# A change to a kernel

A Trainium2 kernel in raw Bass. Each change is traced through the code before it is run; then its result is given, and at the end why.

## The inputs

From the reference program:

~~~python
kernel_name = 'mk_gnn_preln_d2_gnn_r64_76b543'
~~~

The reference program's inputs, by name, type and shape:

~~~text
x: float32 [50000, 256]
src: int32 [12500]
dst: int32 [12500]
edge_attr_16: float32 [12500, 16]
edge_attr_4: float32 [12500, 4]
L0_gnn_W: float32 [256, 256]
L0_gnn_b: float32 [256]
L1_gnn_W_up0: float32 [64, 64]
L1_gnn_W_up1: float32 [64, 64]
L1_gnn_M1: float32 [16, 64]
L1_gnn_M2: float32 [64, 64]
L1_gnn_M3: float32 [64, 64]
L1_gnn_M4: float32 [64, 256]
L1_gnn_W_lin0: float32 [64, 64]
L1_gnn_W_lin1: float32 [64, 64]
L1_gnn_Wsc0: float32 [64, 64]
L1_gnn_Wsc1: float32 [64, 64]
L1_gnn_Wc0: float32 [64, 5]
L1_gnn_Wc1: float32 [64, 4]
L1_gnn_WB0: float32 [64, 64]
L1_gnn_WB1: float32 [64, 64]
L1_gnn_gamma0: float32 [64]
L1_gnn_beta0: float32 [64]
L1_gnn_gamma1: float32 [64]
~~~

## The kernel

This version passes the check below. Parts that the changes do not touch are left out, as marked.

~~~python
from contextlib import ExitStack
import concourse.bass as bass
from concourse import mybir
ALU = mybir.AluOpType
ACT = mybir.ActivationFunctionType
F32 = mybir.dt.float32
BF16 = mybir.dt.bfloat16
F16 = mybir.dt.float16
I32 = mybir.dt.int32
P = 128
N = 50000
E = 12500
D = 256
C = 64
R = 16
J = 4
NG = P * J
G = -(-N // NG)
TAIL = N - (G - 1) * NG
TAILP = TAIL // J
T = -(-E // P)
T += T % 2
S = T // 2
LASTP = E - (P - 1) * T
PAD = T - LASTP
ROW = D + 1
TRASH = N
MSG_ROWS = -(-(N + 2 * P) // P)
ZERO_ROWS = 8
CLEAR_ROWS = 2
EPS = 1e-5
INV3 = 3.0 ** -0.5
XS = 8
NOWHERE = 1 << 20
assert TAIL == TAILP * J and 0 < LASTP < T and S * CLEAR_ROWS < MSG_ROWS and (MSG_ROWS - S * CLEAR_ROWS) % ZERO_ROWS
class Step:
    def __init__(self, b, u, k, n, unroll, looped=False):
        self.b, self.u, self.k, self.n, self.unroll, self.looped = b, u, k, n, unroll, looped
    def at(self, d=0):
        return self.b * self.unroll + (self.u - d)
    def live(self, d=0):
        assert not self.looped or self.k >= d, "more steps have to come before the loop"
        return 0 <= self.k - d < self.n
    def slot(self, d, m):
        return (self.u - d) % m
    def uses(self, d, m):
        return self.b * (self.unroll // m) + (self.u - d) // m + 1
def run(eng, n, skew, body, first=2, unroll=4):
    hi = n // unroll - (1 if n % unroll == 0 else 0)
    for s in range(first * unroll):
        body(Step(s // unroll, s % unroll, s, n, unroll))
    with eng.Fori(first, hi, 1) as b:
        for u in range(unroll):
            body(Step(b, u, first * unroll + u, n, unroll, looped=True))
    for s in range(hi * unroll, n + skew):
        body(Step(s // unroll, s % unroll, s, n, unroll))
def run_groups(eng, skew, body):
    run(eng, G, skew, body, first=1, unroll=XS)
class Signal:
    def __init__(self, sem, base=0):
        self.sem, self.base = sem, base
def done(eng, sem, s, d=0, per=1):
    if s.live(d):
        eng.wait_ge(sem.sem, s.at(d) * per + (per + sem.base))
def landed(eng, slots, s, d=0, dmas=1):
    if s.live(d):
        one = slots[s.slot(d, len(slots))]
        eng.wait_ge(one.sem, s.uses(d, len(slots)) * (16 * dmas) + one.base)
def all_landed(eng, slots, n, dmas=1):
    for i, one in enumerate(slots):
        eng.wait_ge(one.sem, 16 * dmas * len(range(i, n, len(slots))) + one.base)
def reused(slots, n, count):
    return [Signal(one.sem, one.base + 16 * len(range(i, n, len(slots)))) for i, one in enumerate(slots)][:count]
class Chain:
    def __init__(self, eng, sem, per=0, i=0, marked=0):
        self.eng, self.sem, self.base, self.per, self.k = eng, sem.sem, i * per + sem.base, per, marked
    def mark(self, instruction):
        self.k += 1
        instruction.then_inc(self.sem, 1)
    def wait(self):
        self.eng.wait_ge(self.sem, self.base + self.k)
    def __call__(self, instruction):
        self.mark(instruction)
        self.wait()
    def end(self):
        assert self.k == self.per, self.k
def build(nc, x, src, dst, ea16, ea4, W, b, Wup0, Wup1, M1, M2, M3, M4, Wlin0, Wlin1, Wsc0, Wsc1,
          Wc0, Wc1, WB0, WB1, gamma0, beta0, gamma1, out):
    with ExitStack() as ctx:
        def sb(name, shape, dt=F32):
            return ctx.enter_context(nc.sbuf_tensor(name, shape, dt))
        def sem(name):
            return ctx.enter_context(nc.semaphore(name))
        def sems(name, n):
            return [Signal(sem(f"{name}{i}")) for i in range(n)]
        def named(prefix, names):
            return {n: Signal(sem(f"{prefix}_{n}")) for n in names.split()}
        def after(signals, names):
            return {n: Signal(signals[n].sem, signals[n].base + S) for n in names.split()}
        def dram(name, shape, dt=F32):
            return nc.dram_tensor(name, shape, dt, kind="Internal").ap()
# ... lines 102 to 104 left out
        tpw_tab = dram("tpw_tab", [S, P, 2 * D])
        edge_o = dram("edge_o", [S, P, 2 * D])
        edge_x = dram("edge_x", [S, P, 2 * ROW])
        ident = sb("ident", [P, P])
        later = sb("later", [P, 2, 2 * P])
        ones = sb("ones", [P, P])
        ones_bf = sb("ones_bf", [3, P], BF16)
        eps_col = sb("eps_col", [P, 1])
        iota_h = sb("iota_h", [P, G * J], F16)
        trash_i = sb("trash_i", [P, 2], I32)
        trash = sb("trash", [P, 2])
        pair_i = sb("pair_i", [P, T], I32)
        pair_no = sb("pair_no", [P, T])
        valid = sb("valid", [P, T])
        vm1 = sb("vm1", [P, T])
        node_ok = sb("node_ok", [P, G * J])
        zeros = sb("zeros", [P, ZERO_ROWS * ROW])
        w_sb = sb("w_sb", [P, 2, D])
        b_f = sb("b_f", [3, 3, D])
        b_bf = sb("b_bf", [3, 3, D], BF16)
        b3 = sb("b3", [3, 2 * D], BF16)
        bias_f = sb("bias_f", [3, 3, C])
        bias_bf = sb("bias_bf", [3, 3, C], BF16)
        bias3 = sb("bias3", [3, C], BF16)
        up_w = sb("up_w", [P, 2, P])
        lin_w = sb("lin_w", [P, 2, P])
        sc_w = sb("sc_w", [P, 2, P])
        wb_w = sb("wb_w", [P, 2, P])
        fin_w = sb("fin_w", [P, 2, P])
        m_sb = sb("m_sb", [P, 3, P])
        m4_sb = sb("m4_sb", [P, 4 * C])
        sc_twice = sb("sc_twice", [P, 2, C])
        cw = sb("cw", [P, 9 * C])
        poly = sb("poly", [P, 4, 2, C])
        poly_vv = sb("poly_vv", [P, 1, C])
        g_b = sb("g_b", [P, 3, C])
        idx3 = sb("idx3", [P, 3, T], I32)
        src_c = sb("src_c", [P, T])
        dst_c = sb("dst_c", [P, T])
        src_f = sb("src_f", [P, T])
        dst_f = sb("dst_f", [P, T])
        src_delta = sb("src_delta", [P, T])
        dst_delta = sb("dst_delta", [P, T])
        int_a = sb("int_a", [P, T], I32)
        int_b = sb("int_b", [P, T], I32)
# ... lines 150 to 165 left out
        big = sb("big", [P, XS, J * ROW])
        hb = sb("hb", [P, 2, J, D])
        ht = sb("ht", [P, 4, 4 * P])
# ... lines 169 to 213 left out
        bias = sb("bias", [P, C])
        bank = [ctx.enter_context(nc.psum_tensor(f"bank{i}", [P, 512], F32)) for i in range(8)]
# ... lines 216 to 220 left out
        f_rows = [hb[:, a // 2, a % 2 * 2:a % 2 * 2 + 2, :] for a in range(4)]
        def xj(t, slot, width):
            return t[:, slot, 0:J * width].rearrange("p (j d) -> p j d", j=J)
        def by_component(rows):
            return rows.rearrange("p (c x) -> p x c", x=3)
        def groups(table):
            return (table[0:(G - 1) * NG, :].rearrange("(g p j) d -> g p (j d)", p=P, j=J),
                    table[(G - 1) * NG:N, :].rearrange("(p j) d -> p (j d)", j=J))
        x_groups, out_groups, x1_groups = groups(x), groups(out), groups(x1_tab)
        def group(table, s, d=0):
            return (table[1], TAILP) if s.k - d == G - 1 else (table[0][s.at(d)], P)
        def pair(t, s, d=0):
            return t[:, bass.ds(s.at(d) * 2, 2)]
        def rows_of(index):
            return bass.IndirectOffsetOnAxis(ap=index, axis=0)
# ... lines 236 to 254 left out
        loads += [(cw[:, 0:5 * C], Wc0.rearrange("c k -> (c k)").partition_broadcast(P)),
                  (cw[:, 5 * C:9 * C], Wc1.rearrange("c k -> (c k)").partition_broadcast(P))]
        loads += [(g_b[:, i, :], w.partition_broadcast(P)) for i, w in enumerate((gamma0, beta0, gamma1))]
        LOADED, MLP_LOADED = 16 * len(loads), 16 * len(mlp_loads)
        EDGES_LOADED = 16 * len(edge_loads)
        LATER_CLEARS = (MSG_ROWS - S * CLEAR_ROWS) // ZERO_ROWS
        CLEARED = 16 * (S + 2)
        pre = named("pre", "dve_chain consts edges mlp inputs prepared b3 cleared cleared_later deg root dinv dinv_out")
        cnt = named("cnt", "rbf onehot counted turned0 act0 layer1 act1 layer2 act2 layer3 act3 layer4 weights")
        tpw_out = sems("tpw_out", 2)
        p1 = named("p1", "chain_a chain_b chain_m chain_n stats1 root1 norm1 relu1 turned ht xw x1 stats2 root2 norm2 "
                         "relu2 gram idx dinv_got")
        x_in, x1_out, claim_out, dinv_in = sems("x_in", XS), sems("x1_out", 2), sems("claim_out", 1), sems("dinv_in", 2)
        e1 = named("e1", "idx own others chain_a chain_b chain_c eq sidx coef stats root norm relu turned ht xw v "
                         "merged add")
        e1_got, e1_out = sems("e1_got", 4), sems("e1_out", 1)
        e2 = named("e2", "differences chain_m weighted up gram message")
        e2 |= after(e1, "idx own others eq sidx stats root norm relu turned ht merged add")
        e2_got, e2_out, tp_in = sems("e2_got", 4), sems("e2_out", 1), sems("tp_in", 2)
        e3 = named("e3", "chain_p lead m_turned mt a_done a b b_turned bt o_done o summed")
        e3 |= after(e2, "idx stats root norm relu turned ht")
        e3_got, eo_out, ex_out = sems("e3_got", 4), sems("eo_out", 2), sems("ex_out", 4)
        fs = named("fs", "chain grams grams_end products z sums var root weights")
        p2 = named("p2", "relu0 chain_p chain_a chain_b stats root norm relu turned ht y out")
        y_in, y_out = reused(x_in, G, XS), sems("y_out", 2)
        f = named("f", "chain idx rows")
        f_in, f_out = reused(y_in, G, 4), sems("f_out", 4)
        for chain, per in (("chain_a", 1), ("chain_b", 1), ("chain_c", 3)):
            e2[chain] = Signal(e1[chain].sem, S * per)
            e3[chain] = Signal(e1[chain].sem, 2 * S * per)
        n_consts = []
        waited = {nc.gpsimd.engine: sem("waited_pool"), nc.tensor.engine: sem("waited_pe"),
                  nc.vector.engine: sem("waited_dve")}
        def settle(eng):
            eng.sem_inc(waited[eng.engine], 1)
        block = ctx.enter_context(nc.Block())
        @block.gpsimd
        def _(pool):
            g = nc.gpsimd
            n = [0]
            def const(instruction, wait=False):
                n[0] += 1
                instruction.then_inc(pre["consts"].sem, 1)
                if wait:
                    pool.wait_ge(pre["consts"].sem, n[0])
            const(g.memset(ident[:], 0.0), wait=True)
            const(g.affine_select(out=ident[:], in_=ident[:], compare_op=ALU.not_equal, fill=1.0, base=0,
                                  pattern=[[-1, P]], channel_multiplier=1))
            const(g.memset(later[:, 0, :], 1.0))
            const(g.memset(later[:, 1, 0:P], 0.0))
            const(g.memset(later[:, 1, P:2 * P], 1.0), wait=True)
            for a in range(2):
                v = later[:, a, a * P:(a + 1) * P]
                const(g.affine_select(out=v, in_=v, compare_op=ALU.is_gt, fill=0.0, base=0, pattern=[[1, P]],
                                      channel_multiplier=-1))
            const(g.memset(valid[:], 1.0))
            const(g.memset(node_ok[:], 1.0), wait=True)
            const(g.affine_select(out=valid[:], in_=valid[:], compare_op=ALU.is_gt, fill=0.0, base=E,
                                  pattern=[[-1, T]], channel_multiplier=-T))
# ... lines 314 to 329 left out
            def rbf_step(s):
                if s.live():
                    if s.k == 0:
                        pool.wait_ge(pre["consts"].sem, n_consts[1])
                        pool.wait_ge(pre["edges"].sem, EDGES_LOADED)
                    done(pool, cnt["turned0"], s, 2)
                    settle(pool)
                    g.tensor_copy(rbf[:, s.slot(0, 2), :, 0:R],
                                  ea16_sb[:, bass.ds(s.at() * (2 * R), 2 * R)].rearrange("p (a r) -> p a r", a=2)
                                  ).then_inc(cnt["rbf"].sem, 1)
            run(pool, S, 0, rbf_step)
            m = msg_tab.rearrange("(p r) d -> p (r d)", p=P)
            def clear_step(s):
                if s.live():
                    done(pool, p1["stats1"], s, 0)
                    pool.dma_start(m[:, bass.ds(s.at() * (ZERO_ROWS * ROW) + S * CLEAR_ROWS * ROW, ZERO_ROWS * ROW)],
                                   zeros[:]).then_inc(pre["cleared_later"].sem, 16)
            run(pool, LATER_CLEARS, 0, clear_step)
            def claim_step(s):
# ... lines 349 to 369 left out
                if s.live(1):
                    landed(pool, dinv_in, s, 1, dmas=2)
                    settle(pool)
                    g.tensor_copy(dinv_edge[:, bass.ds(s.at(1), 1), :],
                                  got[:, s.slot(1, 2), :].unsqueeze(1)).then_inc(p1["dinv_got"].sem, 1)
            run(pool, T, 1, claim_step)
            def gather(sm, got_sems, s, which, sources, free):
# ... lines 377 to 388 left out
            def scatter_add(sm, out_sems, s, d, table):
                if s.live(d):
                    done(pool, sm["add"], s, d)
                    done(pool, sm["sidx"], s, d)
                    landed(pool, out_sems, s, d + 1, dmas=2)
                    settle(pool)
                    for i in range(2):
                        pool.indirect_dma_start(table, rows_of(sidx[:, s.slot(d, 4), i:i + 1]),
                                                addb[:, s.slot(d, 4), i, :], None,
                                                compute_op=ALU.add).then_inc(out_sems[0].sem, 16)
            def e1_step(s):
                if s.live():
                    gather(e1, e1_got, s, 1, [(xg, x)], lambda s: done(pool, e1["relu"], s, 4))
                if s.k == 4:
                    all_landed(pool, x1_out, G)
                scatter_add(e1, e1_out, s, 4, x1_tab)
            pool.wait_ge(p1["x1"].sem, 2 * G)
            run(pool, S, 4, e1_step)
            all_landed(pool, e1_out, S, dmas=2)
            def e2_step(s):
                if s.live():
                    gather(e2, e2_got, s, 2, [(xg, x1_tab)], lambda s: done(pool, e2["weighted"], s, 4))
                scatter_add(e2, e2_out, s, 5, msg_tab)
# ... lines 412 to 414 left out
            def e3_free(s):
                done(pool, e3["relu"], s, 4)
                landed(pool, ex_out, s, 4)
                done(pool, e3["lead"], s, 4)
                done(pool, e3["m_turned"], s, 4)
                settle(pool)
            def e3_step(s):
                if s.live():
                    gather(e3, e3_got, s, 1, [(xg, x1_tab), (msg_in, msg_tab)], e3_free)
            run(pool, S, 0, e3_step)
            def p2_step(s):
                if s.live():
                    a = s.slot(0, 2)
                    one = Chain(pool, p2["chain_p"], 2, s.at())
                    done(pool, p2["norm"], s, 0)
                    done(pool, p2["turned"], s, 2, per=2)
                    settle(pool)
                    one(g.tensor_tensor(centered[:, a], xj(big, s.slot(0, XS), ROW)[:, :, 0:C],
                                        mv[:, 0, a, :, 0:1].to_broadcast([P, J, C]), ALU.subtract))
                    settle(pool)
                    one(g.tensor_scalar(centered[:, a], centered[:, a], 0.0, None, ALU.max))
                    g.tensor_tensor(hb[:, a, :, 0:C], centered[:, a],
                                    rs[:, 0, a, 0, :].unsqueeze(2).to_broadcast([P, J, C]), ALU.mult
                                    ).then_inc(p2["relu0"].sem, 1)
                    one.end()
            run_groups(pool, 0, p2_step)
            def f_step(s):
                if s.live():
                    a = s.slot(0, 4)
                    landed(pool, f_out, s, 4, dmas=2)
                    settle(pool)
                    g.tensor_copy(idx_e[:, a, :], pair(final_idx, s)).then_inc(f["idx"].sem, 1)
                if s.live(1):
                    done(pool, f["idx"], s, 1)
                    done(pool, f["rows"], s, 1)
                    settle(pool)
                    if s.k == 1:
                        all_landed(pool, y_out, G)
                    for i in range(2):
                        pool.indirect_dma_start(out, rows_of(idx_e[:, s.slot(1, 4), i:i + 1]),
                                                f_rows[s.slot(1, 4)][:, i, :], None, bounds_check=N - 1,
                                                oob_is_err=False).then_inc(f_out[s.slot(1, 4)].sem, 16)
            pool.wait_ge(e3["lead"].sem, S)
            run(pool, S, 1, f_step)
            all_landed(pool, f_out, S, dmas=2)
        @block.sync
        def _(sp):
# ... lines 462 to 471 left out
            def tpw_step(s):
                if s.live(4):
                    done(sp, cnt["weights"], s, 4)
                    sp.dma_start(tpw_tab[s.at(4)], tpb[:, s.slot(4, 2)].rearrange("p a k c -> p (a k c)")
                                 ).then_inc(tpw_out[s.slot(4, 2)].sem, 16)
                if s.live():
                    n = CLEAR_ROWS * ROW
                    sp.dma_start(m[:, bass.ds(s.at() * n, n)], zeros[:, 0:n]).then_inc(pre["cleared"].sem, 16)
            run(sp, S, 4, tpw_step)
            def p1_step(s):
                if s.live():
                    done(sp, p1["x1"], s, XS, per=2)
                    rows, n = group(x_groups, s)
                    sp.dma_start(big[0:n, s.slot(0, XS), 0:J * D], rows).then_inc(x_in[s.slot(0, XS)].sem, 16)
                if s.live(4):
                    done(sp, p1["x1"], s, 4, per=2)
                    rows, n = group(x1_groups, s, 4)
                    sp.dma_start(rows, x1b[0:n, s.slot(4, 2), :]).then_inc(x1_out[s.slot(4, 2)].sem, 16)
            run_groups(sp, 4, p1_step)
            all_landed(sp, tpw_out, S)
            def tp_step(s):
                if s.live():
                    done(sp, e2["message"], s, 2)
                    sp.dma_start(tpb[:, s.slot(0, 2)].rearrange("p a k c -> p (a k c)"),
                                 tpw_tab[s.at()]).then_inc(tp_in[s.slot(0, 2)].sem, 16)
            run(sp, S, 0, tp_step)
            def e3_step(s):
                if s.live():
                    landed(sp, e3_got, s, 0, dmas=4)
                    sp.dma_start(edge_x[s.at()], xg[:, s.slot(0, 4)].rearrange("p a d -> p (a d)")
                                 ).then_inc(ex_out[s.slot(0, 4)].sem, 16)
                if s.live(4):
                    done(sp, e3["o"], s, 4)
                    sp.dma_start(edge_o[s.at(4)].rearrange("p (a d) -> p a d", a=2),
                                 osb[:, s.slot(4, 2), :, D:2 * D]).then_inc(eo_out[s.slot(4, 2)].sem, 16)
            run(sp, S, 4, e3_step)
            def p2_step(s):
                if s.k == 0:
                    all_landed(sp, ex_out, S)
                if s.k == 4:
                    for name in ("relu", "m_turned", "lead"):
                        sp.wait_ge(e3[name].sem, e3[name].base + S)
                if s.live():
                    done(sp, p2["out"], s, XS, per=2)
                    rows, n = group(x1_groups, s)
                    sp.dma_start(big[0:n, s.slot(0, XS), :], rows).then_inc(y_in[s.slot(0, XS)].sem, 16)
                if s.live(4):
                    done(sp, p2["out"], s, 4, per=2)
                    rows, n = group(out_groups, s, 4)
                    sp.dma_start(rows, x1b[0:n, s.slot(4, 2), 0:J * D]).then_inc(y_out[s.slot(4, 2)].sem, 16)
            run_groups(sp, 4, p2_step)
            all_landed(sp, eo_out, S)
            def f_step(s):
                if s.live():
                    a = s.slot(0, 4)
                    done(sp, f["rows"], s, 4)
                    sp.dma_start(big[:, a, 0:2 * D], edge_o[s.at()]).then_inc(f_in[a].sem, 16)
                    sp.dma_start(big[:, a, 2 * D:2 * D + 2 * ROW], edge_x[s.at()]).then_inc(f_in[a].sem, 16)
            run(sp, S, 0, f_step)
            all_landed(sp, y_out, G)
        @block.tensor
        def _(pe):
# ... lines 534 to 572 left out
            def add_product(gram, n, a, b):
                half = n % 2 * C
                return mm(gram[half:half + C, 0:b.shape[-1]], a, b, start=False, stop=False)
            def turn_group(sm, s):
                done(pe, sm["relu1" if sm is p1 else "relu"], s, 2)
                if sm is p2:
                    done(pe, p2["relu0"], s, 2)
                for q in range(2):
                    if s.live(3):
                        pe.wait_ge(sm["ht"].sem, s.at(3) * 2 + q + 1)
                    for j in range(2):
                        for k in range(2):
                            last = nc.tensor.transpose(bank[q][:, (2 * j + k) * P:(2 * j + k + 1) * P],
                                                       hb[:, s.slot(2, 2), 2 * q + j, k * P:(k + 1) * P], ident[:])
                    last.then_inc(sm["turned"].sem, 1)
            def p1_step(s):
                if s.live(2):
# ... lines 590 to 600 left out
                if s.live(2):
                    for q in range(2):
                        if s.live(3):
                            pe.wait_ge(p1["x1"].sem, s.at(3) * 2 + q + 1)
                        pe.wait_ge(p1["ht"].sem, s.at(2) * 2 + q + 1)
                        mm(bank[2 + q][:], ones_bf[:], b3[:], start=True, stop=False)
                        for j in range(2):
# ... lines 608 to 613 left out
            def spread_own(sm, s):
                done(pe, sm["own"], s, 0)
                done(pe, sm["eq"], s, 2)
                for i in range(2):
                    last = mm(spread[s.slot(0, 2)][:, i * P:(i + 1) * P],
                              own[:, s.slot(0, 2), i:i + 1].to_broadcast([P, P]), ident[:],
                              start=True, stop=True)
                last.then_inc(sm["others"].sem, 1)
            def turn(h, to, ready):
                for i in range(2):
                    for k in range(2):
                        last = nc.tensor.transpose(to[:, (2 * i + k) * P:(2 * i + k + 1) * P],
                                                   h[:, i, k * P:(k + 1) * P], ident[:])
                last.then_inc(ready.sem, 1)
            def merge(sm, s, d, rows, to):
                for i in range(2):
                    for k in range(2):
                        last = mm(to[:, i * D:(i + 1) * D], eq[:, s.slot(d, 4), k, i * P:(i + 1) * P],
                                  rows[:, k, 0:D], start=(k == 0), stop=(k == 1))
                last.then_inc(sm["merged"].sem, 1)
# ... lines 634 to 686 left out
            def e3_step(s):
# ... lines 688 to 713 left out
                if s.live(4):
                    done(pe, e3["bt"], s, 4)
                    done(pe, e3["ht"], s, 4)
                    done(pe, e3["o"], s, 6)
                    for i in range(2):
                        for k in range(2):
                            y = o_bank[s.slot(4, 2)][:, i * D + k * P:i * D + (k + 1) * P]
                            at = slice((2 * i + k) * P, (2 * i + k + 1) * P)
                            mm(y, bt[:, at], wb_w[:, k, :], start=True, stop=False)
                            last = mm(y, ht[:, s.slot(4, 4), at], sc_w[:, k, :], start=False, stop=True)
                    last.then_inc(e3["o_done"].sem, 1)
            run(pe, S, 6, e3_step)
            mm(bank[4][:, 0:2 * P], zeros[:, 0:P], zeros[:, 0:2 * P], start=False, stop=True
               ).then_inc(fs["grams_end"].sem, 1)
            pe.wait_ge(fs["grams"].sem, 1)
            for i in range(2):
                mm(bank[i][0:C, 0:C], g_sb[:, i, 1 - i:1 - i + C], sc_twice[:, i, :], start=True,
                   stop=True).then_inc(fs["products"].sem, 1)
            pe.wait_ge(fs["z"].sem, 1)
            mm(bank[2][:, 0:2 * C], ones[0:C, :], z_sb[0:C, 0:2].rearrange("p a c -> p (a c)"), start=True, stop=True)
            mm(bank[2][:, 2 * C:3 * C], ones[:], z_sb[:, 2], start=True, stop=True)
            mm(bank[3][:, 0:5 * C], ones[0:1, :], row_sb[:], start=True, stop=True).then_inc(fs["sums"].sem, 1)
            pe.wait_ge(fs["weights"].sem, 1)
            def p2_step(s):
                if s.live(2):
                    turn_group(p2, s)
                    for q in range(2):
                        if s.live(3):
                            pe.wait_ge(p2["out"].sem, s.at(3) * 2 + q + 1)
                        pe.wait_ge(p2["ht"].sem, s.at(2) * 2 + q + 1)
                        for j in range(2):
                            for k in range(2):
                                y = bank[2 + q][:, j * D + k * P:j * D + (k + 1) * P]
                                last = mm(y, ht[:, q, (2 * j + k) * P:(2 * j + k + 1) * P], fin_w[:, k, :], start=True,
                                          stop=(k == 1))
                                if k == 0:
                                    mm(y[:, 0:C], ones_bf[:], bias3[:], start=False, stop=True)
                        last.then_inc(p2["y"].sem, 1)
            run_groups(pe, 2, p2_step)
        @block.scalar
        def _(act):
            s_act = nc.scalar.activation
            act.wait_ge(pre["consts"].sem, n_consts[0])
            for to, what in mlp_loads:
                act.dma_start(to, what).then_inc(pre["mlp"].sem, 16)
            def count_step(s):
                if s.live():
                    done(act, cnt["turned0"], s, 0)
                    done(act, cnt["layer1"], s, 1)
                    nc.scalar.copy(mlp_t[:, 0, :], bank[2][:, 0:P]).then_inc(cnt["act0"].sem, 1)
                for i, from_ in ((1, bank[3]), (2, bank[6]), (3, bank[7])):
                    if s.live(i):
                        done(act, cnt[f"layer{i}"], s, i)
                        done(act, cnt[f"layer{i + 1}"], s, i + 1)
                        s_act(mlp_t[:, i, :], from_[:, 0:P], ACT.Silu).then_inc(cnt[f"act{i}"].sem, 1)
                if s.live(4):
                    done(act, cnt["layer4"], s, 4)
                    landed(act, tpw_out, s, 6)
                    for i in range(2):
                        last = nc.scalar.copy(tpb[:, s.slot(4, 2), i].rearrange("p k c -> p (k c)"),
                                              bank[4 + i][:, 0:D])
                    last.then_inc(cnt["weights"].sem, 1)
            run(act, S, 4, count_step)
            act.wait_ge(pre["consts"].sem, n_consts[1])
            act.wait_ge(pre["deg"].sem, 1)
            s_act(deg[:], deg[:], ACT.Sqrt).then_inc(pre["root"].sem, 1)
            act.wait_ge(pre["dinv"].sem, 1)
            act.dma_start(dinv_tab.rearrange("(g p j) a -> p g (j a)", p=P, j=J),
                          dinv[:].rearrange("p (g j) -> p g j", j=J)).then_inc(pre["dinv_out"].sem, 16)
            def root(sm, which, k, a, n, s, d=0):
                done(act, sm[f"stats{which}"], s, d)
                s_act(sd[:, k, a, 0:n], mv[:, k, a, 0:n, 1], ACT.Sqrt, bias=eps_col[:]
                      ).then_inc(sm[f"root{which}"].sem, 1)
            def p1_step(s):
                def relu1(j):
                    a = s.slot(1, 2)
                    return s_act(hb[:, a, j, :], xj(big, s.slot(1, XS), D)[:, j, :], ACT.Relu,
                                 bias=rs[:, 0, a, 1, j:j + 1], scale=rs[:, 0, a, 0, j:j + 1])
                def relu2(d, j):
                    a = s.slot(d, 2)
                    return s_act(h2b[:, a, j, 1:ROW], xj(x1b, a, ROW)[:, j, 0:D], ACT.Relu,
                                 bias=rs[:, 1, a, 2, j:j + 1], scale=rs[:, 1, a, 1, j:j + 1])
                if s.live(2):
                    for q in range(2):
                        act.wait_ge(p1["turned"].sem, s.at(2) * 2 + q + 1)
                        if s.live(3):
                            act.wait_ge(p1["xw"].sem, s.at(3) * 2 + q + 1)
                        nc.scalar.copy(ht[:, q, :], bank[q][:]).then_inc(p1["ht"].sem, 1)
                if s.live(4):
                    relu2(4, 2)
# ... lines 804 to 822 left out
            def relu_by_component(h, rows, r, j):
                s_act(h[:, 0:C], rows[:, 0:C], ACT.Relu, bias=r[:, 1, j:j + 1], scale=r[:, 0, j:j + 1])
                return relu_vectors(h, rows, r, j)
            def relu_vectors(h, rows, r, j):
                return s_act(by_component_out(h[:, C:D]), by_component(rows[:, C:D]), ACT.Relu,
                             bias=r[:, 1, j:j + 1], scale=r[:, 0, j:j + 1])
            def by_component_out(h):
                return h.rearrange("p (x c) -> p x c", x=3)
            def merged_rows(sm, out_sems, s, d, merged):
                done(act, sm["merged"], s, d)
                landed(act, out_sems, s, d + 4, dmas=2)
                nc.scalar.copy(addb[:, s.slot(d, 4), :, 0:D], merged[:].rearrange("p (a d) -> p a d", a=2)
                               ).then_inc(sm["add"].sem, 1)
            def e1_step(s):
# ... lines 837 to 845 left out
                if s.live(2):
                    done(act, e1["turned"], s, 2)
                    done(act, e1["xw"], s, 3)
                    nc.scalar.copy(ht[:, 0, :], bank[0][:]).then_inc(e1["ht"].sem, 1)
                if s.live(1):
                    a = s.slot(1, 2)
                    done(act, e1["norm"], s, 1)
                    done(act, e1["turned"], s, 3)
                    for i in range(2):
                        last = s_act(hg[:, a, i, :], xg[:, s.slot(1, 4), i, 0:D], ACT.Relu,
                                     bias=rs[:, 0, a, 1, i:i + 1], scale=rs[:, 0, a, 0, i:i + 1])
                    last.then_inc(e1["relu"].sem, 1)
                if s.live():
                    root(e1, "", 0, s.slot(0, 2), 2, s)
# ... lines 860 to 862 left out
            def e2_step(s):
                if s.live(2):
                    done(act, e2["turned"], s, 2)
                    done(act, e2["up"], s, 3)
                    nc.scalar.copy(ht[:, 0, :], bank[0][:]).then_inc(e2["ht"].sem, 1)
                if s.live(1):
                    a = s.slot(1, 2)
                    done(act, e2["norm"], s, 1)
                    done(act, e2["gram"], s, 3)
                    for i in range(2):
                        last = relu_by_component(h2[:, a, i, 1:ROW], xg[:, s.slot(1, 4), i, :], rs[:, 0, a], i)
                    last.then_inc(e2["relu"].sem, 1)
                if s.live():
                    root(e2, "", 0, s.slot(0, 2), 2, s)
# ... lines 877 to 897 left out
            def e3_step(s):
# ... lines 899 to 908 left out
                if s.live(2):
                    done(act, e3["turned"], s, 2)
                    done(act, e3["o_done"], s, 6)
                    nc.scalar.copy(ht[:, s.slot(2, 4), :], bank[0][:]).then_inc(e3["ht"].sem, 1)
                if s.live(4):
                    done(act, e3["b_turned"], s, 4)
# ... lines 915 to 927 left out
                if s.live(1):
# ... lines 929 to 931 left out
                    for i in range(2):
                        last = relu_by_component(h2[:, a, i, 1:ROW], xg[:, s.slot(1, 4), i, :], rs[:, 0, a], i)
                    last.then_inc(e3["relu"].sem, 1)
                if s.live():
                    root(e3, "", 0, s.slot(0, 2), 2, s)
            run(act, S, 5, e3_step)
            for i in range(2):
                act.wait_ge(fs["var"].sem, i + 1)
                s_act(fin[:, 6 + i, :], fin[:, 4 + i, :], ACT.Sqrt, bias=eps_col[:]).then_inc(fs["root"].sem, 1)
            def p2_step(s):
                a = s.slot(1, 2)
                if s.live(1):
                    done(act, p2["norm"], s, 1)
                    done(act, p2["turned"], s, 3, per=2)
                for q in range(2):
                    if s.live(1):
                        relu_vectors(hb[:, a, q, :], xj(big, s.slot(1, XS), ROW)[:, q, :], rs[:, 0, a], q)
                    if s.live(2):
                        act.wait_ge(p2["turned"].sem, s.at(2) * 2 + q + 1)
                        if s.live(3):
                            act.wait_ge(p2["y"].sem, s.at(3) * 2 + q + 1)
                        nc.scalar.copy(ht[:, q, :], bank[q][:]).then_inc(p2["ht"].sem, 1)
                if s.live():
                    root(p2, "", 0, s.slot(0, 2), J, s)
                if s.live(1):
                    for j in range(2, J):
                        last = relu_vectors(hb[:, a, j, :], xj(big, s.slot(1, XS), ROW)[:, j, :], rs[:, 0, a], j)
                    last.then_inc(p2["relu"].sem, 1)
            run_groups(act, 2, p2_step)
        @block.vector
        def _(dve):
# ... lines 963 to 991 left out
            v.tensor_copy(int_b[:], int_a[:]).then_inc(pre["prepared"].sem, 1)
            def three_parts(chain, f, bf, to):
                chain(v.tensor_copy(bf[:, 0, :], f[:, 0, :]))
                chain(v.tensor_tensor(f[:, 1, :], f[:, 0, :], bf[:, 0, :], ALU.subtract))
                chain(v.tensor_copy(bf[:, 1, :], f[:, 1, :]))
                chain(v.tensor_tensor(f[:, 2, :], f[:, 1, :], bf[:, 1, :], ALU.subtract))
                chain(v.tensor_copy(bf[:, 2, :], f[:, 2, :]))
                chain(v.tensor_scalar(to, bf[:, 0, :], ident[0:3, 0:1], None, ALU.mult))
                chain(v.scalar_tensor_tensor(out=to, in0=bf[:, 1, :], scalar=ident[0:3, 1:2], in1=to,
                                             op0=ALU.mult, op1=ALU.add))
                return v.scalar_tensor_tensor(out=to, in0=bf[:, 2, :], scalar=ident[0:3, 2:3], in1=to,
                                              op0=ALU.mult, op1=ALU.add)
            def onehot_step(s):
                if s.live():
                    done(dve, cnt["counted"], s, 2)
                    for i in range(2):
                        for which, lo, hi in ((0, lo_d, hi_d), (1, lo_s, hi_s)):
                            o = onehot[:, s.slot(0, 2), i, which, :]
                            v.tensor_scalar(o[:, 0:P], iota_h[:, 0:P], lo[:, bass.ds(s.at() * 2 + i, 1)], None,
                                            ALU.is_equal)
                            last = v.tensor_scalar(o[:, P:P + G * J], iota_h[:], hi[:, bass.ds(s.at() * 2 + i, 1)],
                                                   None, ALU.is_equal)
                    last.then_inc(cnt["onehot"].sem, 1)
# ... lines 1015 to 1034 left out
            link(v.tensor_tensor(w_src[:], w_src[:], no_dst[:], ALU.mult))
            dve.wait_ge(pre["root"].sem, 1)
            link(v.reciprocal(dinv[:], deg[:]))
            v.tensor_tensor(dinv2[:], dinv[:], dinv[:], ALU.mult).then_inc(pre["dinv"].sem, 1)
            dve.wait_ge(pre["dinv"].sem, 1)
            def moments(sm, chain, k, rows, s, d=0):
                one = Chain(dve, sm[chain], 1, s.at(d))
                for j, row in enumerate(rows):
                    last = v.bn_stats(st[:, k, j, :], row)
                one.mark(last)
                return one
            def mean_variance(sm, one, signal, k, a, n):
                one.wait()
                settle(dve)
                for j in range(n):
                    last = v.bn_aggr(mv[:, k, a, j, :], st[:, k, j, :])
                last.then_inc(sm[signal].sem, 1)
                one.end()
            def one_over(sm, a, n, s, d):
                one = Chain(dve, sm["chain_b"], 1, s.at(d))
                done(dve, sm["root1" if sm is p1 else "root"], s, d)
                one.mark(v.reciprocal(rs[:, 0, a, 0, 0:n], sd[:, 0, a, 0:n]))
                return one
            def minus_mean(sm, one, a, n):
                one.wait()
                v.scalar_tensor_tensor(out=rs[:, 0, a, 1, 0:n], in0=mv[:, 0, a, 0:n, 0], scalar=-1.0,
                                       in1=rs[:, 0, a, 0, 0:n], op0=ALU.mult, op1=ALU.mult
                                       ).then_inc(sm["norm1" if sm is p1 else "norm"].sem, 1)
                one.end()
            def p1_step(s):
                def own_moments(js):
                    for j in js:
                        last = v.bn_stats(st[:, 0, j, :], xj(big, s.slot(0, XS), D)[:, j, :])
                    return last
# ... lines 1069 to 1100 left out
                if s.live(2):
                    for q in range(2):
                        dve.wait_ge(p1["xw"].sem, s.at(2) * 2 + q + 1)
                        for i in range(2):
                            j = 2 * q + i
                            last = v.scalar_tensor_tensor(
                                out=x1[:, j, 0:D], in0=bank[2 + q][:, i * D:(i + 1) * D],
                                scalar=dinv2[:, bass.ds(s.at(2) * J + j, 1)], in1=xj(big, s.slot(2, XS), D)[:, j, :],
                                op0=ALU.mult, op1=ALU.add)
                        last.then_inc(p1["x1"].sem, 1)
                if s.live():
                    norm = one_over(p1, s.slot(0, 2), J, s, 0)
# ... lines 1113 to 1122 left out
            def same_index(sm, s, d):
                done(dve, sm["others"], s, d)
                done(dve, sm["merged"], s, d + 4)
                for i in range(2):
                    last = v.tensor_scalar(eq[:, s.slot(d, 4), i, :], spread[s.slot(d, 2)][:, 0:2 * P],
                                           own[:, s.slot(d, 2), i:i + 1], None, ALU.is_equal)
                last.then_inc(sm["eq"].sem, 1)
            def count_later(sm, s, d):
                one = Chain(dve, sm["chain_c"], 3, s.at(d))
                done(dve, sm["eq"], s, d)
                for i in range(2):
                    last = v.tensor_tensor_reduce(out=eq_junk[:, i, :], in0=eq[:, s.slot(d, 4), i, :],
                                                  in1=later[:, i, :], scale=1.0, scalar=0.0, op0=ALU.mult,
                                                  op1=ALU.add, accum_out=n_later[:, i:i + 1])
                one.mark(last)
                return one
            def find_last(one, s, d):
                one.wait()
                one.mark(v.scalar_tensor_tensor(out=pair(last_in_pair, s, d), in0=n_later[:], scalar=0.0,
                                                in1=pair(valid, s, d), op0=ALU.is_equal, op1=ALU.mult))
            def offset(one, s, d, delta):
                one.wait()
                one.mark(v.tensor_tensor(sidx_f[:], pair(last_in_pair, s, d), pair(delta, s, d), ALU.mult))
            def scatter_to(sm, one, out_sems, s, d):
                one.wait()
                landed(dve, out_sems, s, d + 4, dmas=2)
                v.tensor_tensor(sidx[:, s.slot(d, 4), :], sidx_f[:], trash[:], ALU.add).then_inc(sm["sidx"].sem, 1)
                one.end()
            def edge_moments(sm, got_sems, s, dmas):
                landed(dve, got_sems, s, 0, dmas=dmas)
                return moments(sm, "chain_a", 0, [xg[:, s.slot(0, 4), i, 0:D] for i in range(2)], s)
            def take_own(sm, s, index):
                done(dve, sm["others"], s, 2)
                if sm is e2:
                    done(dve, e2["differences"], s, 2)
                    v.tensor_scalar(own[:, s.slot(0, 2), 2:4], pair(index, s), -1.0, None, ALU.mult)
                v.tensor_copy(own[:, s.slot(0, 2), 0:2], pair(index, s)).then_inc(sm["own"].sem, 1)
                done(dve, sm["own"], s, 0)
# ... lines 1161 to 1239 left out
            def coefficients(i):
                return poly[:, i].unsqueeze(1).to_broadcast([P, 2, 2, C])
            def both(t):
                return t.unsqueeze(2).to_broadcast([P, 2, 2, C])
            def e3_step(s):
# ... lines 1245 to 1255 left out
                if s.live(3):
# ... lines 1257 to 1260 left out
                    A, Q, B = asb[:, a], asq[:, a], bsb[:, a]
# ... lines 1262 to 1296 left out
            one = Chain(dve, fs["chain"])
            dve.wait_ge(fs["grams_end"].sem, 1)
            dve.wait_ge(e3["summed"].sem, S)
            v.tensor_copy(g_sb[:, 0, :], gram0[:, 0:C + 1])
            v.tensor_copy(row_sb[:], bank[7][0:1, 0:5 * C])
            v.tensor_copy(g_sb[:, 1, 0:C], gram1[:, 0:C]).then_inc(fs["grams"].sem, 1)
            dve.wait_ge(fs["grams"].sem, 1)
            dve.wait_ge(fs["products"].sem, 2)
            for i in range(2):
                v.tensor_tensor(z_sb[0:C, i, :], sc_twice[0:C, i, :], bank[i][0:C, 0:C], ALU.mult)
            v.tensor_scalar(z_sb[:, 2, :], sc_twice[:, 0, :], g_sb[:, 0, 0:1], None, ALU.mult).then_inc(fs["z"].sem, 1)
            dve.wait_ge(fs["sums"].sem, 1)
            one(v.tensor_copy(slot_sum[:], bank[3][:, 0:5 * C]))
            whole = bank[2]
            v.tensor_tensor(fin[:, 0, :], whole[:, 2 * C:3 * C], slot_sum[:, 4 * C:5 * C], ALU.add)
            v.tensor_tensor(fin[:, 1, :], whole[:, 0:C], slot_sum[:, 0:C], ALU.add)
            v.tensor_tensor(fin[:, 2, :], whole[:, C:2 * C], slot_sum[:, C:2 * C], ALU.add)
            one(v.tensor_tensor(fin[:, 3, :], slot_sum[:, 2 * C:3 * C], slot_sum[:, 3 * C:4 * C], ALU.add))
            v.tensor_scalar(fin[:, 0, :], fin[:, 0, :], 1.0 / N, None, ALU.mult)
            v.tensor_scalar(fin[:, 1, :], fin[:, 1, :], 1.0 / N, None, ALU.mult)
            one(v.tensor_tensor(fin[:, 2, :], fin[:, 2, :], fin[:, 3, :], ALU.add))
            v.tensor_scalar(fin[:, 5, :], fin[:, 2, :], 1.0 / (3 * N), None, ALU.mult)
            one(v.tensor_tensor(fin[:, 4, :], fin[:, 0, :], fin[:, 0, :], ALU.mult))
            v.tensor_tensor(fin[:, 4, :], fin[:, 1, :], fin[:, 4, :], ALU.subtract).then_inc(fs["var"].sem, 2)
            dve.wait_ge(fs["root"].sem, 2)
            one(v.reciprocal(fin[:, 6:8, :], fin[:, 6:8, :]))
            v.tensor_tensor(scale[:, 0, :], fin[:, 6, :], g_b[:, 0, :], ALU.mult)
            for k in range(1, 4):
                last = v.tensor_tensor(scale[:, k, :], fin[:, 7, :], g_b[:, 2, :], ALU.mult)
            one(last)
            one(v.tensor_tensor(bias[:], fin[:, 0, :], scale[:, 0, :], ALU.mult))
            v.tensor_tensor(fin_w[:].rearrange("p a c -> p (a c)"), sc_w[:].rearrange("p a c -> p (a c)"),
                            scale[:].rearrange("p a c -> p (a c)"), ALU.mult)
            one(v.tensor_tensor(bias[:], g_b[:, 1, :], bias[:], ALU.subtract))
            one(v.tensor_copy(bias_f[:, 0, :], bias[0:3, :]))
            three_parts(one, bias_f, bias_bf, bias3[:]).then_inc(fs["weights"].sem, 1)
            def p2_step(s):
                if s.live():
                    landed(dve, y_in, s)
                    done(dve, p2["relu0"], s, 2)
                    sums = moments(p2, "chain_a", 0, [xj(big, s.slot(0, XS), ROW)[:, j, 0:D] for j in range(J)], s)
                    mean_variance(p2, sums, "stats", 0, s.slot(0, 2), J)
                o, x1 = xj(x1b, s.slot(2, 2), D), xj(big, s.slot(2, XS), ROW)
                def add_scalars(q):
                    dve.wait_ge(p2["y"].sem, s.at(2) * 2 + q + 1)
                    y = bank[2 + q][:].rearrange("p (j d) -> p j d", j=2)
                    v.tensor_tensor(o[:, 2 * q:2 * q + 2, 0:C], y[:, :, 0:C], x1[:, 2 * q:2 * q + 2, 0:C], ALU.add)
                def add_vectors(q):
                    y = bank[2 + q][:].rearrange("p (j d) -> p j d", j=2)
                    v.tensor_tensor(o[:, 2 * q:2 * q + 2, C:D].rearrange("p j (c x) -> p j c x", x=3),
                                    y[:, :, C:D].rearrange("p j (x c) -> p j c x", x=3),
                                    x1[:, 2 * q:2 * q + 2, C:D].rearrange("p j (c x) -> p j c x", x=3), ALU.add
                                    ).then_inc(p2["out"].sem, 1)
                if s.live(2):
                    landed(dve, y_out, s, 4)
                    add_scalars(0)
                if s.live():
                    norm = one_over(p2, s.slot(0, 2), J, s, 0)
                if s.live(2):
                    add_vectors(0)
                if s.live():
                    minus_mean(p2, norm, s.slot(0, 2), J)
                if s.live(2):
                    add_scalars(1)
                    add_vectors(1)
            run_groups(dve, 2, p2_step)
            def f_step(s):
                if s.live():
                    a = s.slot(0, 4)
                    one = Chain(dve, f["chain"], 2, s.at())
                    landed(dve, f_in, s, 0, dmas=2)
                    o, x1, result = f_o[:, a], f_x[:, a], f_rows[a]
                    one.mark(v.tensor_tensor(o, o, scale[:].rearrange("p k c -> p (k c)").unsqueeze(1)
                                             .to_broadcast([P, 2, D]), ALU.mult))
                    landed(dve, f_out, s, 4, dmas=2)
                    v.tensor_tensor(x1[:, :, 0:C], x1[:, :, 0:C], bias[:].unsqueeze(1).to_broadcast([P, 2, C]), ALU.add)
                    one.wait()
                    for i in range(2):
                        last = v.tensor_tensor(result[:, i, C:D].rearrange("p (c x) -> p c x", x=3),
                                               o[:, i, C:D].rearrange("p (x c) -> p c x", x=3),
                                               x1[:, i, C:D].rearrange("p (c x) -> p c x", x=3), ALU.add)
                    one(last)
                    v.tensor_tensor(result[:, :, 0:C], o[:, :, 0:C], x1[:, :, 0:C], ALU.add).then_inc(f["rows"].sem, 1)
                    one.end()
            run(dve, S, 0, f_step)
_INS = ["x", "src", "dst", "edge_attr_16", "edge_attr_4", "L0_gnn_W", "L0_gnn_b", "L1_gnn_W_up0", "L1_gnn_W_up1",
# ... lines 1383 to 1385 left out
def kernel(**inputs):
# ... lines 1387 to 1392 left out
    for name in _INS:
        a = _np.ascontiguousarray(inputs[name])
        arrays[f"in_{name}_dram"] = a
        args.append(nc.dram_tensor(f"in_{name}_dram", a.shape, _mybir.dt.from_np(a.dtype), kind="ExternalInput").ap())
    args.append(nc.dram_tensor("out_0_dram", (N, D), _mybir.dt.float32, kind="ExternalOutput").ap())
# ... lines 1398 to 1401 left out
~~~

## The check

Each version is built for the chip and then run in the instruction-level simulator with its race detector on. The run must end, and the outputs must be finite and agree with the reference within bounds. A version can fail by a data race, a semaphore race, a deadlock, NaN or inf, wrong values, a read of memory that it has not written, or a refusal by the build. The simulator fills memory that was never written with NaN and refuses most reads of bytes that still belong to an earlier tile.

## Change 1, to the kernel above

~~~diff
--- before.py
+++ after.py
@@ -123,9 +123,6 @@
         b_f = sb("b_f", [3, 3, D])
         b_bf = sb("b_bf", [3, 3, D], BF16)
         b3 = sb("b3", [3, 2 * D], BF16)
-        bias_f = sb("bias_f", [3, 3, C])
-        bias_bf = sb("bias_bf", [3, 3, C], BF16)
-        bias3 = sb("bias3", [3, C], BF16)
         up_w = sb("up_w", [P, 2, P])
         lin_w = sb("lin_w", [P, 2, P])
         sc_w = sb("sc_w", [P, 2, P])
@@ -275,7 +272,7 @@
         e3 |= after(e2, "idx stats root norm relu turned ht")
         e3_got, eo_out, ex_out = sems("e3_got", 4), sems("eo_out", 2), sems("ex_out", 4)
         fs = named("fs", "chain grams grams_end products z sums var root weights")
-        p2 = named("p2", "relu0 chain_p chain_a chain_b stats root norm relu turned ht y out")
+        p2 = named("p2", "relu0 biased chain_p chain_a chain_b stats root norm relu turned ht y out")
         y_in, y_out = reused(x_in, G, XS), sems("y_out", 2)
         f = named("f", "chain idx rows")
         f_in, f_out = reused(y_in, G, 4), sems("f_out", 4)
@@ -437,6 +434,10 @@
                                     rs[:, 0, a, 0, :].unsqueeze(2).to_broadcast([P, J, C]), ALU.mult
                                     ).then_inc(p2["relu0"].sem, 1)
                     one.end()
+                    x1 = xj(big, s.slot(0, XS), ROW)[:, :, 0:C]
+                    g.tensor_tensor(x1, x1, bias[:].unsqueeze(1).to_broadcast([P, J, C]), ALU.add
+                                    ).then_inc(p2["biased"].sem, 1)
+            pool.wait_ge(fs["weights"].sem, 1)
             run_groups(pool, 0, p2_step)
             def f_step(s):
                 if s.live():
@@ -745,9 +746,7 @@
                             for k in range(2):
                                 y = bank[2 + q][:, j * D + k * P:j * D + (k + 1) * P]
                                 last = mm(y, ht[:, q, (2 * j + k) * P:(2 * j + k + 1) * P], fin_w[:, k, :], start=True,
-                                          stop=(k == 1))
-                                if k == 0:
-                                    mm(y[:, 0:C], ones_bf[:], bias3[:], start=False, stop=True)
+                                          stop=True)
                         last.then_inc(p2["y"].sem, 1)
             run_groups(pe, 2, p2_step)
         @block.scalar
@@ -1327,9 +1326,7 @@
             one(v.tensor_tensor(bias[:], fin[:, 0, :], scale[:, 0, :], ALU.mult))
             v.tensor_tensor(fin_w[:].rearrange("p a c -> p (a c)"), sc_w[:].rearrange("p a c -> p (a c)"),
                             scale[:].rearrange("p a c -> p (a c)"), ALU.mult)
-            one(v.tensor_tensor(bias[:], g_b[:, 1, :], bias[:], ALU.subtract))
-            one(v.tensor_copy(bias_f[:, 0, :], bias[0:3, :]))
-            three_parts(one, bias_f, bias_bf, bias3[:]).then_inc(fs["weights"].sem, 1)
+            v.tensor_tensor(bias[:], g_b[:, 1, :], bias[:], ALU.subtract).then_inc(fs["weights"].sem, 1)
             def p2_step(s):
                 if s.live():
                     landed(dve, y_in, s)
@@ -1349,6 +1346,7 @@
                                     ).then_inc(p2["out"].sem, 1)
                 if s.live(2):
                     landed(dve, y_out, s, 4)
+                    done(dve, p2["biased"], s, 2)
                     add_scalars(0)
                 if s.live():
                     norm = one_over(p2, s.slot(0, 2), J, s, 0)
~~~

### Trace

**1. Hunks in diff order.**
- Declarations: `bias_f`, `bias_bf` and `bias3` leave SBUF.
- Semaphores: `p2` gains the name `biased`.
- Pool `p2_step`: a `g.tensor_tensor` is added after `one.end()`. It does in-place `x1 + bias` on columns 0:C of `big` slot `s.slot(0, XS)` and increments `biased`. Before the run, `pool.wait_ge(fs["weights"].sem, 1)` is added.
- PE `p2_step`: the bias matmul into `y[:, 0:C]` (banks 2 and 3) goes, and the remaining matmul has `stop=True`.
- DVE prologue: one copy and `three_parts` go. `fs["weights"]` now rides on the `bias` subtraction.
- DVE `p2_step`: `done(dve, p2["biased"], s, 2)` comes before `add_scalars(0)`.

**2. Removed names.** The printed readers of `bias_f`, `bias_bf` and `bias3` were the deleted DVE lines and the deleted matmul. `three_parts` stays defined, and `ones_bf` is still read in PE `p1_step`. Omitted lines cannot be checked. SBUF shrinks.

**3. Semaphore count.** Printed names: `pre` 13, `cnt` 13, `tpw_out` 2, `p1` 19, the next line 8+2+1+2 = 13, `e1` 19+5, `e2` 6+5+2, `e3` 12+10, `fs` 9, `p2` 13 with the new one, `y_out` 2, `f` 3+4, `waited` 3. The sum is 153, below the 256 on the core, of which some are reserved.

**4. Does `fs["weights"]` still cover `fin_w` for PE?** The last DVE lines are `one(bias = fin0*scale0)`, which waits for completion, then `v.tensor_tensor(fin_w...)`, then the `bias` subtraction carrying `.then_inc(fs["weights"].sem, 1)`. `fin_w` has no increment of its own. The Trainium skill's TensorE page calls the DVE queue strict FIFO, and its VectorE page says that normally the next op does not start until the pipe empties. That page warns that this is no visibility fence, and that an unheld next op starts earlier. All operands here begin at partition 0. The increment fires on completion of the younger instruction, whose 64 elements per partition follow a 256-element `fin_w` write in the same in-order pipe, so its completion comes behind the `fin_w` write. The kernel uses this form widely, as in `last.then_inc` after several `bn_stats`. PE reads `fin_w` only after that increment and after further waits on `p2["ht"]`. The first such wait itself depends on `norm` and moments for group 0, both issued later on DVE.

**5. Same-engine reads of `bias`.** The subtraction reads `bias` after the waited multiplication, so that input is complete. The removed `one(...)` also took a DVE wait on the subtraction itself. Who reads `bias` next on DVE? `f_step` does, with `bias[:].unsqueeze(1)`. Is there an order? Pool waits `fs["weights"] >= 1`, later increments `biased`, and DVE waits `biased >= 1` at step k = 2, long before `f_step`. The path weights → pool → `biased` → DVE closes the lost wait. `scale` was already waited on through `one(last)`.

**6. Pool's read of `bias`.** `bias` is `[P, C]`, and `g_b`, `fin` and `scale` cover all 128 partitions, so rows above 2 are filled too. The pool wait precedes every trip. All operands are SBUF fp32 of shape `[P, 4, 64]`, and no PSUM operand reaches GpSimd, so the instruction is legal.

**7. In-place write against other readers of `big`.** Group 0 uses slot 0. `landed(dve, y_in, s)` then `bn_stats` on 0:D lead to `stats`, ACT's `root`, and DVE's `norm`. Pool waits `done(pool, p2["norm"], s, 0)`, value 1, so the moments see unbiased rows. Pool's own subtraction reads the same 64 columns, and `one(...)` waits for it before the later ops. ACT's `relu_vectors` reads `rows[:, C:D]`, columns 64 to 255 of each 257-wide row, while pool writes 0 to 63. Those bytes are disjoint even if the two run together. `add_vectors` also reads only C:D.

Could the add run before pool's multiplication into `hb` ends? Yes on one core, but that multiplication reads `centered` and `rs`, not `big`. The Trainium skill warns that Q7 cores are not mutually ordered. Here each partition stays with its own core, so the warning does not bite.

**8. DVE consumer, by trip.** At k = 2, `done(dve, p2["biased"], s, 2)` waits for 1, and `add_scalars(0)` reads slot 0. `add_scalars(1)` follows on the same queue. At k = 10, inside the loop, b = 1 and u = 2: `s.at(2)` = 8, the wait is 9, and the slot is (2-2)%8 = 0, now holding group 8. At k = 99, group 97, the wait is 98 and the slot is 1. Pool emits exactly G = 98 increments: ceil(50000/512) = 98, each under `s.live()`.

**9. Slot reuse.** SP reloads slot 0 at k = 8 after `done(sp, p2["out"], s, XS, per=2)`, value 2. DVE issues both `out` increments for group 0 after the `biased` wait, so the pool write is ordered before the DMA. For `f_step`, SP's trips 4 to 101 wait for `out` of every group, so edge loads into `big` come after all pool writes.

In the tail, TAIL = 336 and TAILP = 84. Partitions 84 to 127 keep group 89's rows from slot 1 and get the bias a second time. They stay finite, and `group(out_groups, s, 4)` stores only 84 rows.

**10. Deadlock question.** Pool's new wait needs DVE to finish the `fs` section, which needs the e3 signals. Pool's e3 run and its gathers are issued before that wait, so nothing DVE needs is behind it. In the loop, pool trip k needs `norm` of k, issued by DVE in trip k, and `turned` of k-2. DVE trip k+2 needs `biased` of k. PE's `turned` for k-2 needs `relu0` and `relu` of k-2 and, through bank reuse, `ht` of older groups. `turn_group` does not wait on `biased`, so no cycle forms: each dependence points to an earlier group or an earlier stage.

**11. PSUM and arithmetic.** Each `y` is a separate 128-column piece, j*256 + k*128, covering the 512 columns of bank 2+q. Every matmul has `start=True`. A first matmul clears bits over the whole bank, not data, and nothing accumulates now, so neighbouring pieces keep their values. `last` is still the j = 1, k = 1 matmul, and matmuls complete in order.

The old bias landed in columns 0:C of each node row, the k = 0 piece. The new one enters `x1` in the same columns, and `o = y + x1` includes it once. `f_step` takes its rows from `edge_x` and adds `bias` itself. That table was stored in e3 from `xg`, so the bias is not doubled. Only the fp32 addition order changes.

**12. Weighing.** No fault was followed to an end. The riskiest access is pool's in-place write of `big[..., 0:C]` beside DVE. It is closed on the read-before side by `done(pool, p2["norm"], s, 0)` and on the read-after side by `done(dve, p2["biased"], s, 2)`. The lost DVE wait on `bias` is replaced through that same semaphore. The forecast is that the version passes, with residual risk in the omitted lines.

Verdict before the run: it passes the check (chance of passing: 90 in 100).

### Result

The version passed the check. It also gave the right result on a Trainium2 chip.

## Why change 1 passed

A near version failed with a data race:

~~~text
RaceCondition: Single-core race (core 0)
WRITE(big) without proper synchronization with prior op READ(big) which is Activation instruction #3102, but this WRITE is only synchronized with Activation instructions through #3100.
Prior Instruction I-7814 : ACT Activation out=[dt.float32@hb_set+320:[[2048, 128], [1, 192]]] in=[dt.float32@big_set+321:[[8224, 128], [1, 3], [3, 64]], dt.float32@rs_set+5:[[48, 128], [1, 1]], dt.float32@rs_set+1:[[48, 128], [1, 1]], 0] func=ActivationFunctionType.Relu 
[cut]
~~~

From that version to this one:

~~~diff
--- before.py
+++ after.py
@@ -435,5 +435,5 @@
                                     ).then_inc(p2["relu0"].sem, 1)
                     one.end()
-                    x1 = xj(big, s.slot(0, XS), D)[:, :, 0:C]
+                    x1 = xj(big, s.slot(0, XS), ROW)[:, :, 0:C]
                     g.tensor_tensor(x1, x1, bias[:].unsqueeze(1).to_broadcast([P, J, C]), ALU.add
                                     ).then_inc(p2["biased"].sem, 1)
~~~

The easiest place to break is Pool's new in-place add on `big` beside ACT's `relu_vectors` on the same slot. Pool waits for `norm` and for an older `turned`, not for `relu`, so nothing orders this write after ACT's read. Only disjoint addresses keep it right: `xj(big, s.slot(0, XS), ROW)[:, :, 0:C]` steps 257 elements, so it writes columns 0 to 63 of each row, while ACT reads `[:, C:D]`, columns 64 to 255.

The near version used `D`, a step of 256. Its writes start at 0, 256, 512 and 768. The message's read is `big_set+321` with `[1, 3], [3, 64]`, elements 321 to 512: row 1's columns 64 to 255 in slot 0. The row-2 write covers 512 to 575 and so meets element 512. The output at `hb_set+320` fits `j` = 1, column 64. The writing instruction is cut from the message, but the two versions differ only in the operand of Pool's add, and the version with `ROW` passed, so that add is the writer.

The rule comes from the message and the code: a write that overlaps a read on another engine needs an order. The DVE side is ordered by `norm` before the add and by `done(dve, p2["biased"], s, 2)` after it. What the near version does on a chip is not run.

The trace in hindsight. The forecast was right. Step 7 decided it: it set Pool's columns 0 to 63 against ACT's 64 to 255 "of each 257-wide row", exactly the separation that the near version loses. Step 12 names DVE's ordering as the riskiest point, although ACT's read has no ordering at all and depends on that stride. Recounted: 153 semaphores, 98 groups, TAILP 84, the k = 10 wait of 9 on slot 0, and the k = 99 wait of 98 on slot 1 all hold. Step 2 leaves omitted lines open, and the pass settles them, since the build found no missing name. Step 4's `fin_w` ordering without its own increment was accepted by the simulator, and the one chip run gave the right result.

To carry over. When an in-place update is added to a buffer that another engine reads without a wait, compute both footprints from the actual row stride, to the last element of every row. A stride one element short can turn disjoint columns into a race.
